# A change to a kernel

A Trainium2 kernel in raw Bass. Each change is traced through the code before it is run; then its result is given, and at the end why.

## The inputs

From the reference program:

~~~python
kernel_name = 'mk_sandwich_d2_jaxref_r8_0720e9'
~~~

The reference program's inputs, by name, type and shape:

~~~text
L0_attn_h: float32 [2, 512, 256]
L0_attn_wq: float32 [2048, 256]
L0_attn_bq: float32 [2048]
L0_attn_wk: float32 [2048, 256]
L0_attn_bk: float32 [2048]
L0_attn_wv: float32 [2048, 256]
L0_attn_bv: float32 [2048]
L0_attn_wo: float32 [256, 2048]
L0_attn_bo: float32 [256]
L0_attn_ln_g: float32 [256]
L0_attn_ln_b: float32 [256]
L0_ffn_gate_W_packed: int32 [2048, 128]
L0_ffn_gate_scales: float32 [2048, 8]
L0_ffn_up_W_packed: int32 [2048, 128]
L0_ffn_up_scales: float32 [2048, 8]
L0_ffn_down_W_packed: int32 [256, 1024]
L0_ffn_down_scales: float32 [256, 64]
L1_attn_W_qkv: float32 [768, 256]
L1_attn_W_out: float32 [256, 256]
L1_ffn_lut: float32 [16]
L1_ffn_gate_idx: int32 [688, 256]
L1_ffn_up_idx: int32 [688, 256]
L1_ffn_down_idx: int32 [256, 688]
~~~

## The kernel

This version passes the check below. Parts that the changes do not touch are left out, as marked.

~~~python
from contextlib import ExitStack
import concourse.bass as bass
from concourse import mybir
ALU = mybir.AluOpType
ACT = mybir.ActivationFunctionType
AX_X = mybir.AxisListType.X
F32 = mybir.dt.float32
F16 = mybir.dt.float16
BF16 = mybir.dt.bfloat16
FP8 = mybir.dt.float8e4
I32 = mybir.dt.int32
U16 = mybir.dt.uint16
U8 = mybir.dt.uint8
P = 128
B, S, D = 2, 512, 256
TPB = S // P
KC = D // P
HEADS, DK = 16, 128
# ... lines 19 to 28 left out
GROUP = 6
# ... lines 30 to 36 left out
DONE = GROUP + HEADS
POWER_AT = (DONE + 3, DONE + 7)
MLP = 2048
M_TILES = MLP // P
# ... lines 41 to 57 left out
INTER = 688
I_TILES = -(-INTER // P)
LUT = 16
# ... lines 61 to 63 left out
DOWN_COLS = I_TILES * D
HALF = P // 2
REST = INTER - FULL
CHUNKS = tuple((c, min(512, GU_COLS - c)) for c in range(0, GU_COLS, 512)) + tuple(
    (GU_COLS + c, 512) for c in range(0, DOWN_COLS, 512))
# ... lines 69 to 75 stand in the diff
A_UNITS = 2 * B
ROWS_OF = ((0, TPB), (TPB, 2 * TPB), (TPB, TPB + 2), (TPB + 2, 2 * TPB))
RUN1, RUN2, RUN3, RUN4 = 0, M_TILES, B * M_TILES, B * M_TILES + I_TILES
RUN2_HALF = M_TILES // 2
RUN4_HALF = I_TILES // 2
JOINT = (RUN3 + I_TILES - 1, RUN4 + RUN4_HALF - 1, RUN4 + I_TILES - 1)
JOINT_PAIRS = (FULL * 2 // 512, (C_COLS + FULL * 2) // 512)
EVENTS = ((0, 0, "y"), (0, 0, "x"), (0, 1, "y"), (0, 1, "x"), (1, 0, "y"), (1, 0, "x"), (1, 2, "y"), (1, 2, "x"),
          (2, 0, "y"), (2, 0, "x"), (1, 3, "y"), (1, 3, "x"), (2, 2, "y"), (2, 2, "x"), (2, 3, "y"), (2, 3, "x"),
# ... lines 85 to 91 stand in the diff
def sandwich(nc, x_in, per_head, bqT, bkT, bvT, bo, gT, bT, ropes, w1T, packed, scales, codes, lut, out):
    with ExitStack() as ctx:
        def sb(name, shape, dt):
            return ctx.enter_context(nc.sbuf_tensor(name, shape, dt))
        def sem(name):
            return ctx.enter_context(nc.semaphore(name))
        bank = [ctx.enter_context(nc.psum_tensor(f"bank{i}", [P, 512], F32)) for i in range(8)]
        acc_bank, row_bank, proj_bank, o_bank = bank[0:2], bank[2:6], bank[6], bank[7]
# ... lines 100 to 110 left out
        var_eps = sb("var_eps", [P, B * TPB], F32)
        minus_half = sb("minus_half", [P, B * TPB], F32)
# ... lines 113 to 119 stand in the diff
        xTl = sb("xTl", [P, KC, B * S], F16)
        identf = sb("identf", [P, P], F32)
        identb = sb("identb", [P, P], BF16)
        maskb = sb("maskb", [P, P], BF16)
        zerob = sb("zerob", [P, 512], BF16)
# ... lines 125 to 159 left out
        pT = sb("pT", [P, 2, TPB, 2, S], F16)
# ... lines 161 to 173 left out
        side_bank = bank[6:8]
# ... lines 175 to 186 left out
        phi = [prob[:, 1, 2 * i:2 * i + 2, :] for i in range(2)]
        kv, kv_sum, k_sum, num, den, att, ones = [stage[:, i // 2, i % 2 * 512:(i % 2 + 1) * 512] for i in range(7)]
# ... lines 189 to 216 left out
        d_hot = sem("d_hot")
        t_lut = sem("t_lut")
        a_w2 = sem("a_w2")
# ... lines 220 to 228 left out
        t_qkv = sem("t_qkv")
        a_expo = sem("a_expo")
        d_phi = sem("d_phi")
        d_kv = sem("d_kv")
        d_ones = sem("d_ones")
        d_carry = sem("d_carry")
        d_cum = sem("d_cum")
        d_ksum = sem("d_ksum")
# ... lines 237 to 242 stand in the diff
        t_out1 = sem("t_out1")
        g_const = sem("g_const")
# ... lines 245 to 250 left out
        a_y = sem("a_y")
# ... lines 252 to 309 left out
        def lookup(s):
            c0, n = CHUNKS[s // 2]
            rows = slice(s % 2 * HALF, (s % 2 + 1) * HALF)
# ... lines 313 to 321 left out
        def y_halves(phase, part):
            passes = [e[:2] for e in SHIFTED if e[2] == "y"]
            return sum(len(rows_of(q)) // 2 for _, q in passes[:passes.index((phase, part))])
        def x_pass(phase, part):
            return [e[:2] for e in SHIFTED if e[2] == "x"].index((phase, part))
        def turn_bank(phase, b, c):
            return proj_bank if (phase, b) == (1, 0) else side_bank[c]
        def half_bank(phase, u):
            return side_bank[{(2, 1): 1, (3, 1): 1, (2, 3): 1}.get((phase, u), 0)]
        def half_turn(phase, u):
            return B * len(TURNS) + HALF_TURNS.index((phase, u))
        def qkv_bank(u, i):
            return side_bank[((0, 1, 0), (1, 0, 1), (1, 0, 1), (1, 0, 1))[u][i]]
        def out_bank(u):
            return side_bank[(0, 1, 0, 1)[u]]
        def tokens(u):
            return slice(u * UNIT, (u + 1) * UNIT)
        def pieces_of(n):
            if RUN2 <= n < RUN3:
                unit, j = B + (n - RUN2) // RUN2_HALF, (n - RUN2) % RUN2_HALF
            elif n >= RUN4:
# ... lines 343 to 373 left out
        def _(sp):
# ... lines 375 to 429 left out
            for s in range(LOOKUPS):
                if s >= 4:
                    sp.wait_ge(a_idx16, s // 2 - 1)
                c0, n, rows, _, _ = lookup(s)
                for h in range(2):
                    sp.dma_start(idx[h * HALF:(h + 1) * HALF, s % 4, 0:n], codes[rows, c0:c0 + n]).then_inc(s_idx[s % 4], 16)
            for part in (0, 2, 3):
                rows = row_slice(part)
# ... lines 438 to 441 left out
        def _(pool):
# ... lines 443 to 467 left out
            def rotate(u):
# ... lines 469 to 478 left out
                if u - 2 in RESIDUAL_STEPS:
                    pool.wait_ge(g_res, RESIDUAL_STEPS.index(u - 2) + 1)
                for w, part in enumerate((low, high)[0:1 if u == 0 else 2]):
                    pool.tensor_tensor(rr[low, w, :], cos_a[part], sin_b[part], ALU.subtract)
                    pool.tensor_tensor(rr[high, w, :], cos_b[part], sin_a[part], ALU.add).then_inc(g_rot, 1)
# ... lines 484 to 500 left out
            def scaled(j):
# ... lines 502 to 504 left out
                for c in range(NIBBLES):
                    code = bits_of(j // 2)[:, c, j % 2, :].bitcast(FP8)
                    pool.tensor_tensor(w32[j % 3][:, c, :], code, scl[:, j % 4, :], ALU.mult).then_inc(g_w32, 1)
            def low_inter(n):
# ... lines 509 to 513 left out
                if joint is not None:
                    pool.wait_ge(g_il, n)
                    if own is not None:
                        last.then_inc(g_own, 1)
                        pool.wait_ge(g_own, 1 + (n == JOINT[-1]))
# ... lines 519 to 522 left out
            def clear_pads(pair):
                pool.wait_ge(a_w2, 2 * pair + 2)
                o = pair // 3 * C_COLS + 2 * FULL
                for w in (wh[3], wl[3]):
                    pads = w[:, o:o + P].rearrange("p (i n) -> p i n", n=HALF)[:, :, REST:HALF]
# ... lines 528 to 538 stand in the diff
                n, rows = event(phase, part, what), row_slice(part)
                scale = 1.0 if what == "x" or (phase, part) in COPIED else ATT1_SCALE if phase == 2 else FFN_SCALE
                pool.wait_ge(d_var, n + 1)
                pool.tensor_scalar(var_eps[:, rows], mv[:, rows, 1], LN_EPS / scale ** 2, None, ALU.add).then_inc(g_var, 1)
                pool.wait_ge(g_var, n + 1)
                pool.tensor_tensor(rstd[:, rows], var_eps[:, rows], minus_half[:, rows], ALU.pow).then_inc(g_rstd, 1)
                pool.wait_ge(g_rstd, n + 1)
            def low_att(u):
                pool.wait_ge(a_atth, u + 1)
                if u >= 2:
                    pool.wait_ge(t_out1, u - 1)
                pool.tensor_tensor(attl[u % 2], att, atth[u % 2], ALU.subtract).then_inc(g_attl, 1)
# ... lines 551 to 565 left out
            for m in range(M_TILES):
# ... lines 567 to 579 left out
                if m == 9:
                    rstd_of(1, 2, "x")
                if m == 10:
                    rstd_of(2, 0, "y")
                if m == 11:
                    rstd_of(2, 0, "x")
# ... lines 586 to 613 stand in the diff
                    rstd_of(3, 2, "y")
            rstd_of(3, 3, "y")
        @block.scalar
        def _(act):
# ... lines 618 to 621 left out
            def std0_of(i, b, eps, scale=1.0):
                act.wait_ge(d_var0, place(b) + 1)
                act.activation(std0[:, i, :], mv0[:, b, :, 1], ACT.Sqrt, bias=eps[:, 0:1], scale=scale).then_inc(a_std0, 1)
# ... lines 625 to 641 left out
            def normal_y(phase, part):
                act.wait_ge(d_shift, SHIFTED.index((phase, part, "y")) + 1)
                for i, last in enumerate(normal(part, [nrm[:, t, :] for t in rows_of(part)], sums_of(phase, part))):
                    if i % 2:
                        last.then_inc(a_y, 1)
            def normal_x(phase, part):
                act.wait_ge(d_shift, SHIFTED.index((phase, part, "x")) + 1)
                normal(part, [nrm[:, t, :] for t in rows_of(part)], [x[:, t, :] for t in rows_of(part)])[-1].then_inc(a_nrm, 1)
# ... lines 650 to 653 left out
            def high_w(j):
                act.wait_ge(s_w[j % 4], 16 * (j // 4 + 1))
                last = act.activation(w_high(j), stage[:, j % 4, :], ACT.Copy, scale=W_SCALE)
# ... lines 657 to 665 stand in the diff
            high_w(1)
            std0_of(2 + FIRST, FIRST, eps_ln)
# ... lines 668 to 702 left out
            def step(s):
# ... lines 704 to 715 left out
                    high_qk(s + 1, 1)
# ... lines 717 to 723 stand in the diff
                    normal_x0(*X0_NORM_AT[s])
                if s in X0_TURN_AT:
                    high_xT0(OTHER, (X0_TURN_AT[s],))
                if s == DONE + 4:
                    normal_y(0, 0)
# ... lines 729 to 744 left out
            def high_xT(phase, b, cs=range(KC)):
                for c in cs:
                    act.wait_ge(t_xT, TURNS.index((phase, b)) * KC + c + 1)
                    act.activation(xTh[:, c, b * S:(b + 1) * S], turn_bank(phase, b, c)[:, :], ACT.Copy, scale=X_SCALE).then_inc(a_xTh, 1)
            def high_half(phase, u):
                act.wait_ge(t_xT, half_turn(phase, u) + 1)
                act.activation(xTh[:, :, tokens(u)], half_bank(phase, u)[:, :].rearrange("p (c n) -> p c n", n=UNIT),
                               ACT.Copy, scale=X_SCALE).then_inc(a_xTh, 1)
            def to_idx16(pair):
# ... lines 754 to 759 left out
                if pair >= 2:
                    act.wait_ge(d_hot, 2 * (pair - 1))
# ... lines 762 to 768 stand in the diff
                act.wait_ge(t_gate, n + 1)
                if n >= 2:
                    act.wait_ge(d_inter, n - 1)
                act.activation(gel[0:rows, n % 2, :], G_bank[n % 2][0:rows, :], func,
                               scale=1 / (X_SCALE * W_SCALE)).then_inc(a_gelu, 1)
            def gated(n, func, rows=P, between=lambda: None):
                if n:
                    gate_of(n, func, rows)
                between()
                act.wait_ge(d_inter, n + 1)
                if n >= 2:
# ... lines 780 to 785 stand in the diff
                        act.wait_ge(d_phi, 2 * (u - 1) + w + 1)
                    act.activation(pos[:, w, :], qkv_bank(u, w)[:, :], ACT.Relu, scale=1 / (X_SCALE * W_SCALE))
                    act.activation(expo[:, w, :], qkv_bank(u, w)[:, :], ACT.Exp, scale=1 / (X_SCALE * W_SCALE)).then_inc(a_expo, 1)
            def high_att(u):
                act.wait_ge(d_att, u + 1)
                if u >= 2:
                    act.wait_ge(t_out1, u - 1)
                act.activation(atth[u % 2], att, ACT.Copy).then_inc(a_atth, 1)
# ... lines 794 to 817 left out
            def weights_of_pair(pair):
                for s in range(2 * pair, 2 * pair + 2):
                    looked_up(s)
# ... lines 821 to 852 left out
            for m in range(M_TILES):
# ... lines 854 to 863 left out
                if m == 11:
                    normal_y(2, 0)
                if m == 12:
                    exponents(2)
                    normal_x(2, 0)
                if m == 13:
# ... lines 870 to 894 stand in the diff
                for h in range(2):
                    dve.memset(entry[h * HALF:(h + 1) * HALF, e:e + 1], float(2 * e + h)).then_inc(d_entry, 1)
            dve.wait_ge(d_entry, LUT)
            def spread_of(phase, part, what, src):
                n = event(phase, part, what)
                for t, rows in zip(rows_of(part), src):
                    last = dve.bn_stats(stats[:, t, :], rows)
                last.then_inc(d_bn, 1)
                gathered(phase, part, what)
# ... lines 904 to 918 left out
            def shifted(phase, part, what):
                n, rows = event(phase, part, what), row_slice(part)
                dve.wait_ge(g_rstd, n + 1)
                dve.scalar_tensor_tensor(out=shift[:, rows], in0=mv[:, rows, 0], scalar=-1.0, in1=rstd[:, rows],
                                         op0=ALU.mult, op1=ALU.mult).then_inc(d_shift, 1)
# ... lines 924 to 938 left out
            def first_norm():
                dve.wait_ge(a_std0, 1)
                dve.reciprocal(rstd0[:, 0, :], std0[:, 0, :]).then_inc(d_rstd0, 1)
# ... lines 942 to 947 left out
            def other_norms():
                dve.wait_ge(a_std0, 4)
                dve.reciprocal(rstd0[:, 1:4, :], std0[:, 1:4, :]).then_inc(d_rstd0, 1)
# ... lines 951 to 1114 left out
            def block_out(phase, part):
                if (phase, part) in COPIED:
                    return row_tiles(nrm, part)
                return [row_tile(side_bank if phase == 2 else acc_bank, t) for t in rows_of(part)]
            def take_sums(phase, part, scale):
# ... lines 1120 to 1126 left out
                dve.wait_ge(d_acc, SUMS.index((phase, part)) + 1)
            def joined(phase, part):
                rows = row_slice(part)
                dve.tensor_tensor(x[:, rows, :], x[:, rows, :], nrm[:, rows, :], ALU.add).then_inc(d_x, 1)
            def add(phase, part):
                dve.wait_ge(g_rstd, event(phase, part, "y") + 1)
                if (phase, part) in COPIED:
                    normalised(part, row_tiles(nrm, part), row_tiles(nrm, part)).then_inc(d_y, 1)
                    dve.wait_ge(d_y, 1)
                else:
                    normalised(part, row_tiles(nrm, part), block_out(phase, part)).then_inc(d_acc, 1)
                    dve.wait_ge(d_acc, SUMS.index((phase, part)) + 1)
                joined(phase, part)
            def added(phase, part):
                dve.wait_ge(a_y, y_halves(phase, part) + len(rows_of(part)) // 2)
                joined(phase, part)
            def spread_of_x(phase, part):
                dve.wait_ge(d_x, ADDS.index((phase, part)) + 1)
                spread_of(phase, part, "x", row_tiles(x, part))
            def norm(phase, part):
                dve.wait_ge(g_rstd, event(phase, part, "x") + 1)
                normalised(part, row_tiles(nrm, part), row_tiles(x, part)).then_inc(d_nrm, 1)
            def attention_sums(b):
                dve.wait_ge(t_op, UNITS if b == FIRST else DONE)
                dve.wait_ge(g_res, B * TPB)
                take_sums(0, b, 1 / (P_SCALE * W_SCALE))
            def low_fp4(j):
                w, cols = q_piece(j)
                dve.wait_ge(a_fh, j + 1)
                dve.scalar_tensor_tensor(out=fl[w][:, :, cols], in0=w32[j % 3][:, :, :], scalar=W_SCALE * FP4_AS_FP8,
                                         in1=fh[w][:, :, cols], op0=ALU.mult, op1=ALU.subtract).then_inc(d_fl, 1)
            def low_xT(phase, b, cs=range(KC)):
                for c in cs:
                    dve.wait_ge(a_xTh, TURNS.index((phase, b)) * KC + c + 1)
                    dve.scalar_tensor_tensor(out=xTl[:, c, b * S:(b + 1) * S], in0=turn_bank(phase, b, c)[:, :], scalar=X_SCALE,
                                             in1=xTh[:, c, b * S:(b + 1) * S],
                                             op0=ALU.mult, op1=ALU.subtract).then_inc(d_xTl, 1)
            def low_half(phase, u):
                dve.wait_ge(a_xTh, half_turn(phase, u) + 1)
                dve.scalar_tensor_tensor(out=xTl[:, :, tokens(u)],
                                         in0=half_bank(phase, u)[:, :].rearrange("p (c n) -> p c n", n=UNIT), scalar=X_SCALE,
                                         in1=xTh[:, :, tokens(u)], op0=ALU.mult, op1=ALU.subtract).then_inc(d_xTl, 1)
            def lut_halves():
                dve.wait_ge(s_lut, 16)
                dve.wait_ge(g_twice, 1)
                for h in range(2):
                    rows = slice(h * HALF, (h + 1) * HALF)
# ... lines 1174 to 1179 left out
            def entries_hit(pair, part):
                n = CHUNKS[pair][1]
                if part == 0:
                    dve.wait_ge(a_idx16, pair + 1)
# ... lines 1184 to 1190 stand in the diff
            def product_of(n):
                dve.wait_ge(a_gelu, n + 1)
# ... lines 1193 to 1205 left out
            def feature(u, w):
                dve.wait_ge(a_expo, 2 * u + w + 1)
                if u >= 2:
                    dve.wait_ge(g_num, u - 1)
                dve.scalar_tensor_tensor(out=phi[u % 2][:, w, :], in0=expo[:, w, :], scalar=1.0, in1=pos[:, w, :],
                                         op0=ALU.min, op1=ALU.add).then_inc(d_phi, 1)
            def weighted(u):
                dve.wait_ge(t_qkv, 3 * u + 3)
                dve.wait_ge(d_phi, 2 * u + 1)
# ... lines 1215 to 1241 stand in the diff
                dve.tensor_tensor(att, num, den, ALU.mult).then_inc(d_att, 1)
            for s in STEPS:
                step(s)
                if s in POWER_AT:
                    unpacked(POWER_AT.index(s))
# ... lines 1247 to 1264 left out
            for m in range(M_TILES):
# ... lines 1266 to 1283 left out
                if m == 12:
                    dve.memset(ones[:, 0:UNIT], 1.0).then_inc(d_ones, 1)
                    dve.memset(ones[:, UNIT:UNIT + 1], 0.0).then_inc(d_ones, 1)
                    dve.memset(ones[:, UNIT + 1:S], 1.0).then_inc(d_ones, 1)
            for m in range(M_TILES):
                product_of(RUN2 + m)
                if m == 0:
                    dve.wait_ge(t_down, RUN2)
# ... lines 1292 to 1301 left out
                if m == 3:
                    low_half(2, 0)
                    low_half(2, 1)
                if m == 4:
                    hits_beside(RUN2 + m)
                if m == 5:
                    dve.wait_ge(d_ones, 3)
# ... lines 1309 to 1327 stand in the diff
                    added(1, 2)
                    spread_of_x(1, 2)
                    entries_hit(HIT_AT[RUN2 + m], 0)
                    shifted(1, 2, "x")
                    entries_hit(HIT_AT[RUN2 + m], 1)
                if m == 10:
                    dve.wait_ge(t_out1, 2)
# ... lines 1335 to 1340 left out
                if m == 12:
                    shifted(2, 0, "x")
                    hits_beside(RUN2 + m)
                if m == 13:
                    feature(2, 0)
                    weighted(2)
                    feature(2, 1)
# ... lines 1348 to 1396 stand in the diff
                if m == 4:
                    add(3, 0)
                    dve.wait_ge(t_down, RUN4 + RUN4_HALF)
                    spread_of(3, 2, "y", block_out(3, 2))
                if m == 5:
                    add(3, 2)
            dve.wait_ge(t_down, RUN4 + I_TILES)
# ... lines 1404 to 1406 left out
        def _(pe):
            def product(dst, lhs, rhs, start, stop, skip=False):
                terms = ((lhs[0], rhs[0]), (lhs[0], rhs[1]), (lhs[1], rhs[0]))
                for i, (l, r) in enumerate(terms):
                    last = pe.matmul(dst, l, r, start=start and i == 0, stop=stop and i == 2, skip_group_check=skip)
                return last
            pe.wait_ge(g_ident, 3)
            def turn_norm0(b, cs=range(KC)):
# ... lines 1415 to 1418 left out
                for c in cs:
                    for t in range(TPB):
                        last = pe.transpose((proj_bank if b == OTHER else T_bank[c])[:, t * P:(t + 1) * P], nrm[:, b * TPB + t, c * P:(c + 1) * P],
                                            identf[:, :])
# ... lines 1423 to 1433 stand in the diff
                    pe.wait_ge(g_wl, by_pool)
                pe.wait_ge(d_wl, by_dve)
            def scores(u, q):
# ... lines 1437 to 1446 left out
                pe.matmul(row_bank[q][:, q * P:n], identb[:, :], maskb[:, :], start=False, stop=True).then_inc(t_S, 1)
            def project(u, w):
# ... lines 1449 to 1459 left out
                for c in range(KC):
                    ws = of_head(h, w, c)
# ... lines 1462 to 1466 left out
            def project_v(u):
# ... lines 1468 to 1472 left out
                for t in range(TPB):
                    for c in range(KC):
                        xs = [a[:, c, b * S + t * P:b * S + (t + 1) * P] for a in (xTh, xTl)]
                        ws = of_head(h, 2, c)
                        last = product(o_bank[:, t * P:(t + 1) * P], xs, ws, c == 0, c == KC - 1)
                last.then_inc(t_v, 1)
            def weigh(u):
# ... lines 1480 to 1483 left out
                for k in range(TPB):
                    vs = [a[:, p, k * P:(k + 1) * P] for a in (vh, vl)]
                    ps = [pT[:, p, k, i, k * P:S] for i in range(2)]
                    last = product(o_bank[:, k * P:S], vs, ps, k == 0, k == TPB - 1)
                last.then_inc(t_pv, 1)
            def out_project(u):
                b, h, p = head(u)
                pe.wait_ge(d_ol, u + 1)
# ... lines 1492 to 1498 stand in the diff
                    for q in range(TPB):
# ... lines 1500 to 1504 left out
                if s in X0_TURN_AT:
                    pe.wait_ge(d_rope, 2 * (s + 2) + 1)
# ... lines 1507 to 1516 stand in the diff
                if s == UNITS:
                    pe.wait_ge(d_xTl, TURNS.index((1, 0)) * KC + 1)
# ... lines 1519 to 1523 left out
                if s == UNITS:
                    pe.wait_ge(d_pl, TPB * UNITS)
                    pe.wait_ge(d_xTl, (TURNS.index((1, 0)) + 1) * KC)
                    gate_up(0, fp4_weights(0), beside_first, 0, (0,))
                if there(s + 2):
# ... lines 1529 to 1537 stand in the diff
                    for t in range(TPB):
                        last = pe.transpose(turn_bank(phase, b, c)[:, t * P:(t + 1) * P], nrm[:, b * TPB + t, cols(c)], identf[:, :])
                    last.then_inc(t_xT, 1)
            def turn_half(phase, u):
                if u == 3:
                    pe.wait_ge(d_nrm, phase - 1)
                else:
                    pe.wait_ge(a_nrm, x_pass(phase - 1, u if u >= B else 0) + 1)
                for c in range(KC):
                    for t in range(2):
                        last = pe.transpose(half_bank(phase, u)[:, c * UNIT + t * P:c * UNIT + (t + 1) * P],
                                            nrm[:, 2 * u + t, c * P:(c + 1) * P], identf[:, :])
                last.then_inc(t_xT, 1)
            def turned_half(phase, u):
                pe.wait_ge(d_xTl, half_turn(phase, u) + 1)
            def x_parts(tokens, c):
                return [a[:, c, tokens] for a in (xTh, xTl)]
            def even_odd(c):
                return slice(c, D, NIBBLES)
# ... lines 1557 to 1571 stand in the diff
                    o = (w * FT + f) * P
                    for c in range(KC):
                        last = product(qkv_bank(u, i)[:, f * UNIT:(f + 1) * UNIT], [a[:, c, o:o + P] for a in (w1h, w1l)],
                                       x_parts(tokens(u), c), c == 0, c == KC - 1)
                last.then_inc(t_qkv, 1)
            def out_project1(u):
                pe.wait_ge(g_attl, u + 1)
                for t in range(2):
                    for f in range(FT):
                        o = f * UNIT + t * P
                        ws = [a[:, f, 3 * D:4 * D] for a in (w1h, w1l)]
                        last = product(out_bank(u)[:, t * D:(t + 1) * D], [a[u % 2][:, o:o + P] for a in (atth, attl)], ws,
                                       f == 0, f == FT - 1)
                last.then_inc(t_out1, 1)
            def gate_up(n, weights, beside, k, ws=(0, 1)):
                tiles, columns, _ = pieces_of(n)
                width = S // len(tiles)
                for w in ws:
                    banks, done = ((G_bank, t_gate), (U_bank, t_up))[w]
                    if n >= 2:
                        pe.wait_ge(d_inter if w or n - 2 in JOINT else a_gelu, n - 1)
                    own = [(i, m) for i, m in enumerate(tiles) if w == 0 or n not in JOINT or m < I_TILES - 1]
                    for i, m in own:
                        for c in range(KC):
                            last = product(banks[n % 2][:, i * width:(i + 1) * width], weights(w, m, c),
                                           x_parts(columns, c), c == 0, c == KC - 1)
# ... lines 1598 to 1603 stand in the diff
                pe.wait_ge(g_il, n + 1)
                for i, m in enumerate(tiles):
                    ws = weights(2, m, 0)
                    for j, t in enumerate(row_tiles):
# ... lines 1608 to 1614 stand in the diff
                    last = pe.matmul(to, both, w, start=False, stop=False, skip_group_check=True)
                return last
            def last_down(n, weights):
                tiles, _, row_tiles = pieces_of(n)
                for hidden, terms, ready in ((ih, (0, 1), a_ih), (il, (0,), g_il)):
                    pe.wait_ge(ready, n + 1)
                    for i, m in enumerate(tiles):
                        ws = weights(2, m, 0)
                        for j, t in enumerate(row_tiles):
                            o = i * UNIT + j * P
                            to = acc_bank[t // 2 % 2][:, t % 2 * D:t % 2 * D + D]
# ... lines 1626 to 1639 left out
            def table_weights(b):
                def weights(w, m, c):
# ... lines 1642 to 1644 left out
                    if b == 0 and m % 2 == 0:
                        pe.wait_ge(a_w2, 2 * (GATE_PAIRS + m // 2 + 1))
# ... lines 1647 to 1654 left out
            def beside_second(k):
                if k in (1, 3, 5, 7):
                    look_up(2 + k // 2)
                if k == 8:
                    pe.wait_ge(a_w2, 12)
# ... lines 1660 to 1666 left out
                if k == 11:
                    pe.wait_ge(a_expo, 1)
                    project1(0, 2)
                if k == 12:
                    pe.wait_ge(a_expo, 2)
                    project1(1, 0)
                if k == 13:
                    pe.wait_ge(d_kv, 1)
                    project1(1, 1)
                if k == 14:
                    pe.wait_ge(a_expo, 3)
                    project1(1, 2)
                if k == 17:
                    pe.wait_ge(a_expo, 4)
                    pe.wait_ge(d_kv, 2)
                    look_up(6)
                if k == 19:
                    pe.wait_ge(a_w2, 14)
# ... lines 1685 to 1687 left out
                if k == 25:
                    pe.wait_ge(a_y, y_halves(2, 0) + 2)
# ... lines 1690 to 1694 left out
                if k == 27:
                    pe.wait_ge(a_expo, 5)
                    project1(2, 2)
                if k == 28:
                    pe.wait_ge(a_expo, 6)
                    turn_half(3, 0)
# ... lines 1701 to 1735 stand in the diff
                if m:
# ... lines 1737 to 1743 stand in the diff
            for m in range(M_TILES):
# ... lines 1745 to 1754 stand in the diff
            pe.wait_ge(g_pads, 2 * len(JOINT_PAIRS))
            for m in range(I_TILES):
                gate_up(RUN3 + m, table_weights(0), beside_third, 2 * m)
# ... lines 1758 to 1765 stand in the diff
                    turned_half(3, 3)
# ... lines 1767 to 1775 stand in the diff
    import numpy as np
# ... lines 1777 to 1793 left out
    def by_hidden(w):
        rows = w.shape[0]
# ... lines 1796 to 1823 left out
~~~

## The check

Each version is built for the chip and then run in the instruction-level simulator with its race detector on. The run must end, and the outputs must be finite and agree with the reference within bounds. A version can fail by a data race, a semaphore race, a deadlock, NaN or inf, wrong values, a read of memory that it has not written, or a refusal by the build. The simulator fills memory that was never written with NaN and refuses most reads of bytes that still belong to an earlier tile.

## Change 1, to the kernel above

~~~diff
--- before.py
+++ after.py
@@ -69,7 +69,7 @@
 PAIRS = len(CHUNKS)
 LOOKUPS = 2 * PAIRS
 HIT_AT = {12: 0, 13: 1, 14: 2, 15: 3, 16: 4, 18: 5, 20: 6, 25: 7, 28: 8}
-LOOKED_UP_AT = {14: 0, 15: 1, 16: 2, 17: 3, 18: 4, 19: 5, 24: 6, 31: 7, 32: 8}
+LOOKED_UP_AT = {14: 0, 15: 1, 16: 2, 17: 3, 18: 4, 19: 5, 24: 6, 32: 7, 33: 8}
 CODES_AT = {9: 0, 11: 1, 13: 2, 14: 3, 15: 4, 16: 5, 19: 6, 21: 7, 26: 8}
 GATE_PAIRS = -(-GU_COLS // 512)
 UNIT = S // 2
@@ -85,7 +85,7 @@
           (3, 0, "y"), (3, 2, "y"), (3, 3, "y"))
 SHIFTED = tuple(e for e in EVENTS if e[:2] in ((0, 0), (0, 1), (1, 0), (1, 2), (2, 0), (2, 2)))
 COPIED = ((0, 0), (0, 1), (3, 0))
-SUMS = ((0, 0), (0, 1), (1, 3), (3, 0), (2, 3), (3, 2), (3, 3))
+SUMS = ((0, 0), (0, 1), (1, 3), (2, 3), (3, 0), (3, 2), (3, 3))
 ADDS = ((0, 1), (1, 0), (1, 2), (2, 0), (1, 3), (2, 2), (2, 3), (3, 0), (3, 2), (3, 3))
 TURNS = ((0, 0), (0, 1), (1, 0), (1, 1))
 HALF_TURNS = ((2, 0), (2, 1), (2, 2), (3, 0), (3, 1), (2, 3), (3, 2), (3, 3))
@@ -113,7 +113,7 @@
         rstd = sb("rstd", [P, B * TPB], F32)
         shift = sb("shift", [P, B * TPB], F32)
         eps_ln = sb("eps_ln", [P, 1], F32)
-        unread = sb("unread", [P, 1], F32)
+        unread = sb("unread", [P, 5], F32)
         xT = sb("xT", [P, 2, S], F32)
         stage = sb("stage", [P, 4, W_COLS], F32)
         xTh = sb("xTh", [P, KC, B * S], F16)
@@ -237,6 +237,7 @@
         g_den = sem("g_den")
         g_num = sem("g_num")
         d_den = sem("d_den")
+        d_weights = sem("d_weights")
         d_att = sem("d_att")
         a_atth = sem("a_atth")
         g_attl = sem("g_attl")
@@ -528,11 +529,12 @@
                     pool.memset(pads, 0.0).then_inc(g_pads, 1)
             def weights_of(u):
                 rows = phi[u % 2][:, 1, :]
-                pool.wait_ge(d_ksum, u + 1)
                 pool.wait_ge(d_phi, 2 * u + 2)
                 if u:
                     pool.wait_ge(d_att, u)
-                pool.tensor_tensor(den, rows, k_sum, ALU.mult).then_inc(g_den, 1)
+                if u < 2:
+                    pool.wait_ge(d_ksum, u + 1)
+                    pool.tensor_tensor(den, rows, k_sum, ALU.mult).then_inc(g_den, 1)
                 pool.wait_ge(d_cum, u + 1)
                 pool.tensor_tensor(num, rows, kv_sum, ALU.mult).then_inc(g_num, 1)
             def rstd_of(phase, part, what):
@@ -586,28 +588,27 @@
                 if m == 6:
                     for pair in JOINT_PAIRS:
                         clear_pads(pair)
-                if m == 14:
+                if m == 15:
                     weights_of(2)
             for m in range(I_TILES):
-                if m == 0:
+                if m == 1:
                     low_att(2)
+                if m == 2:
+                    weights_of(3)
+                    rstd_of(2, 2, "y")
+                if m == 3:
+                    low_att(3)
+                if m == 5:
+                    rstd_of(2, 3, "x")
                 low_inter(RUN3 + m)
                 if m == 0:
                     rstd_of(1, 3, "y")
                     rstd_of(1, 3, "x")
-                if m == 1:
-                    rstd_of(2, 2, "y")
-                if m == 2:
+                if m == 3:
                     rstd_of(2, 2, "x")
-                if m == 3:
-                    weights_of(3)
-                if m == 5:
-                    low_att(3)
+                    rstd_of(2, 3, "y")
             for m in range(I_TILES):
                 low_inter(RUN4 + m)
-                if m == 0:
-                    rstd_of(2, 3, "y")
-                    rstd_of(2, 3, "x")
                 if m == 3:
                     rstd_of(3, 0, "y")
                 if m == 4:
@@ -657,9 +658,9 @@
                 if j >= HEADS:
                     last = act.activation(stage[:, j % 4, :], stage[:, j % 4, :], ACT.Copy, scale=W_SCALE)
                 last.then_inc(a_wh, 1)
-            def table(func):
-                act.activation(unread[:, :], eps_ln[:, :], func)
-            table(ACT.Sqrt)
+            def table(func, i):
+                act.activation(unread[:, i:i + 1], eps_ln[:, :], func)
+            table(ACT.Sqrt, 0)
             std0_of(0, FIRST, eps_twice, 1.0 + LN_EPS)
             high_w(0)
             high_xT0(FIRST)
@@ -717,7 +718,7 @@
                 if s == -1:
                     std0_of(1, OTHER, eps_twice, 1.0 + LN_EPS)
                     std0_of(2 + OTHER, OTHER, eps_ln)
-                    table(ACT.Exp)
+                    table(ACT.Exp, 1)
                 for j in LOWS_AT.get(s + 1, ()):
                     high_w(j)
                 if s in X0_NORM_AT:
@@ -762,7 +763,7 @@
                 act.activation(idx16[pair % 2][:, :, 0:n], idx[:, s:s + 2, 0:n], ACT.Copy).then_inc(a_idx16, 1)
             def looked_up(s):
                 c0, n, rows, w_h, w_l = lookup(s)
-                act.wait_ge(t_lut, s // 2 + 1)
+                act.wait_ge(t_lut, s + 1)
                 act.activation(w_h, side_bank[1 - s % 2][0:HALF, 0:n], ACT.Copy)
                 act.activation(w_l, side_bank[1 - s % 2][HALF:P, 0:n], ACT.Copy).then_inc(a_w2, 1)
             def gate_of(n, func, rows=P):
@@ -780,6 +781,8 @@
                     act.wait_ge(t_down, n - 1)
                 act.activation(ih[n % 2][0:rows, :], inter[0:rows, n % 2, :], ACT.Copy).then_inc(a_ih, 1)
             def exponents(u):
+                if u == 3:
+                    table(ACT.Exp, 3)
                 for w in range(2):
                     act.wait_ge(t_qkv, 3 * u + w + 1)
                     if u:
@@ -870,25 +873,27 @@
                     high_half(3, 0)
                     high_half(3, 1)
             def between_third(m):
+                if m == 1:
+                    high_half(2, 3)
+                    high_att(2)
                 if m == 3:
-                    exponents(3)
+                    normal_y(2, 2)
+                    high_att(3)
+                if m == 4:
+                    normal_x(2, 2)
                 if m == 5:
-                    high_att(3)
+                    high_half(3, 2)
+            table(ACT.Silu, 2)
             for m in range(I_TILES):
-                if m == 0:
-                    high_att(2)
                 gated(RUN3 + m, ACT.Silu, i_rows(m), lambda: between_third(m))
                 if m == 0:
                     weights_of_pair(LOOKED_UP_AT[RUN3])
-                if m == 2:
-                    high_half(2, 3)
-                    normal_y(2, 2)
-                if m == 3:
-                    normal_x(2, 2)
-                if m == 4:
-                    high_half(3, 2)
+                    weights_of_pair(LOOKED_UP_AT[RUN3 + 1])
+                if m == 1:
+                    exponents(3)
+                    table(ACT.Silu, 2)
             for m in range(I_TILES):
-                gated(RUN4 + m, ACT.Silu, P, lambda: high_half(3, 3) if m == 2 else None)
+                gated(RUN4 + m, ACT.Silu, P, lambda: high_half(3, 3) if m == 1 else None)
         @block.vector
         def _(dve):
             for e in range(LUT // 2):
@@ -1184,7 +1189,7 @@
                     if pair == 0:
                         dve.wait_ge(d_fl, Q_PIECES)
                 if pair >= 2:
-                    dve.wait_ge(t_lut, pair - 1)
+                    dve.wait_ge(t_lut, 2 * (pair - 1))
                 for e in range(4 * part, 4 * part + 4):
                     last = dve.tensor_scalar(hot[pair % 2][e][:, :, 0:n], idx16[pair % 2][:, :, 0:n], entry[:, e:e + 1], None, ALU.is_equal)
                 last.then_inc(d_hot, 1)
@@ -1215,27 +1220,42 @@
                 dve.scalar_tensor_tensor(out=kv, in0=qkv_bank(u, 2)[:, :], scalar=ATT_SCALE / (X_SCALE * W_SCALE),
                                          in1=phi[u % 2][:, 0, :], op0=ALU.mult, op1=ALU.mult).then_inc(d_kv, 1)
                 dve.wait_ge(d_kv, u + 1)
-            def running_sums(u):
+            def key_sums(u):
                 keys = phi[u % 2][:, 0, :]
                 if u % 2:
                     dve.wait_ge(d_ksum, u)
                     dve.tensor_tensor(keys[:, firsts], keys[:, firsts], k_sum[:, lasts], ALU.add).then_inc(d_carry, 1)
+                    dve.wait_ge(d_carry, u)
+                if u == 3:
+                    dve.wait_ge(d_weights, 1)
+                elif u:
+                    dve.wait_ge(g_den, u)
+                dve.tensor_tensor_scan(k_sum, ones, keys, 0.0, ALU.mult, ALU.add).then_inc(d_ksum, 1)
+            def value_sums(u):
+                if u % 2:
                     dve.wait_ge(d_cum, u)
                     dve.tensor_tensor(kv[:, firsts], kv[:, firsts], kv_sum[:, lasts], ALU.add).then_inc(d_carry, 1)
                     dve.wait_ge(d_carry, u + 1)
                 if u:
-                    dve.wait_ge(g_den, u)
-                dve.tensor_tensor_scan(k_sum, ones, keys, 0.0, ALU.mult, ALU.add).then_inc(d_ksum, 1)
-                if u:
                     dve.wait_ge(g_num, u)
                 dve.tensor_tensor_scan(kv_sum, ones, kv, 0.0, ALU.mult, ALU.add).then_inc(d_cum, 1)
-            def inverted(u):
-                dve.wait_ge(g_den, u + 1)
+            def weights_of(u):
+                dve.wait_ge(d_ksum, u + 1)
+                dve.wait_ge(d_phi, 2 * u + 2)
+                dve.wait_ge(d_att, u)
+                dve.tensor_tensor(den, phi[u % 2][:, 1, :], k_sum, ALU.mult).then_inc(d_weights, 1)
+            def guarded(u):
+                if u < 2:
+                    dve.wait_ge(g_den, u + 1)
+                else:
+                    dve.wait_ge(d_weights, u - 1)
                 dve.tensor_scalar(den, den, CUM_EPS, None, ALU.add).then_inc(d_den, 1)
-                dve.wait_ge(d_den, 2 * u + 1)
-                dve.reciprocal(den, den).then_inc(d_den, 1)
+                dve.wait_ge(d_den, 3 * u + 1)
+            def inverted(u, half):
+                part = den[:, half * UNIT:(half + 1) * UNIT]
+                dve.reciprocal(part, part).then_inc(d_den, 1)
             def attend(u):
-                dve.wait_ge(d_den, 2 * u + 2)
+                dve.wait_ge(d_den, 3 * u + 3)
                 dve.wait_ge(g_num, u + 1)
                 if u:
                     dve.wait_ge(g_attl, u)
@@ -1309,19 +1329,25 @@
                     feature(0, 0)
                     weighted(0)
                     feature(0, 1)
-                    running_sums(0)
+                    key_sums(0)
+                    value_sums(0)
                 if m == 6:
                     feature(1, 0)
-                    inverted(0)
+                    guarded(0)
+                    for half in range(2):
+                        inverted(0, half)
                     attend(0)
                     feature(1, 1)
                 if m == 7:
                     weighted(1)
-                    running_sums(1)
+                    key_sums(1)
+                    value_sums(1)
                 if m == 8:
                     dve.wait_ge(t_down, RUN2 + RUN2_HALF)
                     spread_of(1, 2, "y", block_out(1, 2))
-                    inverted(1)
+                    guarded(1)
+                    for half in range(2):
+                        inverted(1, half)
                     attend(1)
                     shifted(1, 2, "y")
                 if m == 9:
@@ -1348,49 +1374,55 @@
                     low_half(3, 0)
                     low_half(3, 1)
                 if m == 14:
-                    running_sums(2)
+                    key_sums(2)
+                    weights_of(2)
                 if m == 15:
-                    inverted(2)
-                    attend(2)
+                    guarded(2)
+                    inverted(2, 0)
+                    value_sums(2)
             for m in range(I_TILES):
-                if m == 3:
-                    feature(3, 0)
                 product_of(RUN3 + m)
                 if m == 0:
                     dve.wait_ge(t_down, RUN3)
                     spread_of(1, 3, "y", block_out(1, 3))
+                    inverted(2, 1)
                     add(1, 3)
                     spread_of_x(1, 3)
+                    attend(2)
+                    norm(1, 3)
+                    low_half(2, 3)
                 if m == 1:
-                    norm(1, 3)
+                    feature(3, 0)
+                    key_sums(3)
+                    weighted(3)
+                    feature(3, 1)
+                    weights_of(3)
+                    guarded(3)
+                    value_sums(3)
                     dve.wait_ge(t_out1, 3)
                     spread_of(2, 2, "y", block_out(2, 2))
                 if m == 2:
+                    inverted(3, 0)
                     shifted(2, 2, "y")
-                    low_half(2, 3)
+                    inverted(3, 1)
+                    attend(3)
+                if m == 3:
                     added(2, 2)
                     spread_of_x(2, 2)
                     shifted(2, 2, "x")
-                if m == 3:
-                    feature(3, 1)
-                    weighted(3)
-                    running_sums(3)
+                    dve.wait_ge(t_out1, 4)
+                    spread_of(2, 3, "y", block_out(2, 3))
                 if m == 4:
-                    inverted(3)
+                    add(2, 3)
+                    spread_of_x(2, 3)
                     low_half(3, 2)
-                    attend(3)
+                if m == 5:
+                    norm(2, 3)
             for m in range(I_TILES):
                 product_of(RUN4 + m)
                 if m == 0:
-                    dve.wait_ge(t_out1, 4)
-                    spread_of(2, 3, "y", block_out(2, 3))
                     dve.wait_ge(t_down, RUN4)
                     take_sums(3, 0, FFN_SCALE)
-                    add(2, 3)
-                    spread_of_x(2, 3)
-                if m == 1:
-                    norm(2, 3)
-                if m == 2:
                     low_half(3, 3)
                 if m == 3:
                     spread_of(3, 0, "y", block_out(3, 0))
@@ -1423,11 +1455,11 @@
                     last.then_inc(t_xT, 1)
             def keep_warm(n):
                 with pe.Fori(0, n):
-                    for _ in range(4):
+                    for _ in range(2):
                         pe.matmul(S_bank[1][:, :], identb[:, :], zerob[:, :], start=True, stop=True)
-            keep_warm(4)
+            keep_warm(8)
             turn_norm0(FIRST)
-            keep_warm(1)
+            keep_warm(3)
             def lows_done(j):
                 by_dve, by_pool = lows_before(j + 1)
                 if by_pool:
@@ -1492,7 +1524,8 @@
                 for t in range(TPB):
                     os_ = [a[:, p, t * P:(t + 1) * P] for a in (oh, ol)]
                     ws = of_head(h, 3)
-                    last = product(acc_bank[t // 2][:, t % 2 * D:t % 2 * D + D], os_, ws, False, False, skip=True)
+                    opens = u in (0, GROUP, DONE) and t % 2 == 0
+                    last = product(acc_bank[t // 2][:, t % 2 * D:t % 2 * D + D], os_, ws, opens, False, skip=True)
                 last.then_inc(t_op, 1)
             def step(s):
                 if there(s):
@@ -1507,10 +1540,8 @@
                     turn_norm0(OTHER, (X0_TURN_AT[s],))
                 if s == GROUP + 2:
                     pe.wait_ge(d_part, 1)
-                    open_sums()
                 if s == DONE + 2:
                     pe.wait_ge(d_acc, 1)
-                    open_sums()
                 if s == UNITS - 1:
                     pe.wait_ge(d_rope, 2 * UNITS)
                     turn_norm(1, 0, even_odd, (0,))
@@ -1529,9 +1560,6 @@
                     project(s + 2, 1)
                 if there(s - 1):
                     weigh(s - 1)
-            def open_sums(banks=acc_bank):
-                for a in banks:
-                    pe.matmul(a[:, :], identb[:, :], zerob[:, :], start=True, stop=False, skip_group_check=True)
             def turn_norm(phase, b, cols, cs=range(KC)):
                 pe.wait_ge(a_nrm, x_pass(phase - 1, b) + 1)
                 for c in cs:
@@ -1557,15 +1585,17 @@
             def look_up(pair):
                 pe.wait_ge(a_lut, LUT // 2)
                 if pair:
-                    pe.wait_ge(a_w2, 2 * pair)
+                    pe.wait_ge(a_w2, 2 * pair - 1)
                 n = CHUNKS[pair][1]
-                for e in range(LUT // 2):
-                    if e % 4 == 0:
-                        pe.wait_ge(d_hot, 2 * pair + e // 4 + 1)
-                    for i in range(2):
+                for i in range(2):
+                    for e in range(LUT // 2):
+                        if e % 4 == 0:
+                            pe.wait_ge(d_hot, 2 * pair + e // 4 + 1)
                         last = pe.matmul(side_bank[1 - i][:, 0:n], spread[:, e, :], hot[pair % 2][e][:, i, 0:n],
                                          start=e == 0, stop=e == LUT // 2 - 1)
-                last.then_inc(t_lut, 1)
+                    last.then_inc(t_lut, 1)
+                    if i == 0 and pair:
+                        pe.wait_ge(a_w2, 2 * pair)
             def project1(u, i):
                 w = (1, 0, 2)[i]
                 for f in range(FT):
@@ -1598,6 +1628,10 @@
                     if own:
                         last.then_inc(done, 1)
                     beside(k + w)
+            def opens_sum(n, i, t):
+                of_unit = n - RUN2 if RUN2 <= n < RUN3 else n - RUN4
+                first = of_unit % (RUN2_HALF if n < RUN3 else RUN4_HALF) == 0 if of_unit >= 0 else n in (RUN1, RUN3)
+                return first and i == 0 and t % 2 == 0
             def down(n, weights):
                 tiles, _, row_tiles = pieces_of(n)
                 width = S // len(tiles)
@@ -1608,7 +1642,7 @@
                         o = i * width + j * P
                         hs = [a[n % 2][:, o:o + P] for a in (ih, il)]
                         to = acc_bank[t // 2 % 2][:, t % 2 * D:t % 2 * D + D]
-                        last = joint_product(to, hs[0], ws) if n in JOINT and m == I_TILES - 1 else product(to, hs, ws, False, False, skip=True)
+                        last = joint_product(to, hs[0], ws) if n in JOINT and m == I_TILES - 1 else product(to, hs, ws, opens_sum(n, i, t), False, skip=True)
                 last.then_inc(t_down, 1)
             def joint_product(to, both, ws):
                 for w in ws:
@@ -1701,35 +1735,28 @@
                 if k == 29:
                     pe.wait_ge(d_kv, 3)
                     turn_half(3, 1)
-                if k == 31:
-                    turned_half(3, 1)
-                    look_up(7)
             def beside_third(k):
-                if k == 1:
-                    look_up(8)
+                if k == 2:
+                    pe.wait_ge(a_w2, LOOKUPS - 1)
+                    turn_half(2, 3)
                 if k == 3:
-                    pe.wait_ge(a_w2, LOOKUPS)
-                    out_project1(2)
-                if k == 5:
-                    turn_half(2, 3)
-                if k == 6:
                     turned_half(2, 3)
                     project1(3, 0)
-                    pe.wait_ge(a_y, y_halves(2, 2) + 1)
+                    pe.wait_ge(a_w2, LOOKUPS)
                     project1(3, 1)
-                if k == 7:
                     pe.wait_ge(a_expo, 7)
                     project1(3, 2)
-                if k == 9:
+                if k == 4:
                     pe.wait_ge(a_expo, 8)
+                    out_project1(2)
+                if k == 8:
+                    pe.wait_ge(d_kv, 4)
+                    out_project1(3)
+                if k == 10:
                     turn_half(3, 2)
             def beside_fourth(k):
-                if k == 1:
-                    pe.wait_ge(d_kv, 4)
-                    out_project1(3)
-                if k == 5:
+                if k == 3:
                     turn_half(3, 3)
-            open_sums()
             for s in STEPS:
                 step(s)
             for m in range(M_TILES):
@@ -1737,7 +1764,6 @@
                     gate_up(RUN1 + m, fp4_weights(0), beside_first, 2 * m)
                 if m == 1:
                     pe.wait_ge(d_acc, SUMS.index((0, 1)) + 1)
-                    open_sums()
                 if m:
                     down(RUN1 + m - 1, fp4_weights(0))
             pe.wait_ge(g_wl, lows_before(W_PIECES)[1])
@@ -1745,10 +1771,8 @@
                 gate_up(RUN2 + m, fp4_weights(1), beside_second, 2 * m)
                 if m == 1:
                     pe.wait_ge(a_y, y_halves(1, 0) + 1)
-                    open_sums(acc_bank[0:1])
                 if m == 1 + RUN2_HALF:
                     pe.wait_ge(a_y, y_halves(1, 0) + 2)
-                    open_sums(acc_bank[1:2])
                 down(RUN2 + m - 1, fp4_weights(m > 0))
             turned_half(3, 1)
             pe.wait_ge(a_w2, 2 * GATE_PAIRS)
@@ -1758,8 +1782,10 @@
                 if m == 1:
                     pe.wait_ge(a_y, y_halves(1, 2) + 1)
                     pe.wait_ge(d_acc, SUMS.index((1, 3)) + 1)
-                    open_sums()
                 down(RUN3 + m - 1, table_weights(0) if m else fp4_weights(1))
+                if m == 0:
+                    look_up(7)
+                    look_up(8)
             turned_half(3, 2)
             for m in range(I_TILES):
                 if m == RUN4_HALF:
@@ -1767,9 +1793,6 @@
                 gate_up(RUN4 + m, table_weights(1), beside_fourth, 2 * m)
                 if m == 1:
                     pe.wait_ge(d_acc, SUMS.index((3, 0)) + 1)
-                    open_sums(acc_bank[0:1])
-                if m == 1 + RUN4_HALF:
-                    open_sums(acc_bank[1:2])
                 down(RUN4 + m - 1, table_weights(m > 0))
             last_down(RUN4 + I_TILES - 1, table_weights(1))
 def kernel(**inputs):
~~~

### Trace

**Step 1. Hunks in order.**
- `LOOKED_UP_AT`: pairs 7 and 8 move from 31, 32 to 32, 33.
- `SUMS`: (2,3) now precedes (3,0), which changes `d_acc` targets.
- `unread` grows to [P,5] (16 bytes more) and `table` gets a column index.
- New semaphore `d_weights`. Pool `weights_of` does the `den` product only for u < 2.
- Pool: `weights_of`, `low_att` and `rstd_of` move across RUN2 to RUN4.
- ACT: `looked_up` waits for `t_lut` s+1. Extra table calls. `exponents(3)`, `high_att`, `high_half` and the norms move.
- DVE: the hot wait doubles. `running_sums` splits into `key_sums` and `value_sums`. New DVE `weights_of`. `inverted` splits into `guarded` and two halves. The RUN3 and RUN4 schedules change.
- PE: `keep_warm` counts. `open_sums` is removed in favour of `opens` and `opens_sum`. `look_up` runs half by half. The `beside_*` work moves.

**Step 2. Do the accumulators open correctly?** In `out_project`, `opens = u in (0, GROUP, DONE) and t % 2 == 0`, and `product` uses start only on term 0. t=0 opens bank 0 and t=2 opens bank 1. Trainium skill, "PSUM — Partial Sum Buffer": a start matmul clears the bits of the whole 2 KiB bank for its quadrants, and later matmuls without start overwrite where bits are clear. So t=1 overwrites columns D to 2D on its first term, then adds.
For `opens_sum`: RUN1=0, RUN2=16, RUN3=32, I_TILES=6, RUN4=38, RUN4_HALF=3. n=0 and n=32 give a negative `of_unit` and membership, so true. n=16 and 24 give 0 modulo 8. n=38 and 41 give 0 modulo 3. n=20 gives 4, false. The joint pieces 37, 40 and 43 never open. The `d_acc` and `a_y` waits that guarded the old opening stay in place. Sound.

**Step 3. `d_acc` order.** DVE increments for (0,0), (0,1), (1,3), then (2,3) at RUN3 m=4, then (3,0) at RUN4 m=0. The new tuple gives (2,3) target 4 and (3,0) target 5, in agreement.

**Step 4. Lookup banks.** `looked_up(s)` reads `side_bank[1 - s % 2]`. For pair 8, i=0 writes bank 1 after `a_w2` ≥ 15, which covers s=14. i=1 writes bank 0 after ≥ 16, which covers s=15. ACT for s=16 waits for 17, and that increment follows i=0. Hot slot reuse waits for `2 * (pair - 1)`, which equals both increments of pair-2. The lookups of 7 and 8 come after `turned_half(3, 1)`. Closed by those waits.

**Step 5. Side banks in RUN3.** k=2 waits for `a_w2` 17, so bank 1 is read out, and `turn_half(2, 3)` writes it. k=3: `turned_half(2, 3)`, then `project1(3, 0)` to bank 1. `a_w2` 18, then `project1(3, 1)` to bank 0. `a_expo` 7, then `project1(3, 2)` to bank 1. k=4: `a_expo` 8, then `out_project1(2)` to bank 0. k=8: `d_kv` 4, then `out_project1(3)` to bank 1. k=10: bank 0 again, after `a_nrm` for (2,2), which follows the ACT reads. DVE's statistics of it precede the shift that ACT waits for. Ordered.

**Step 6. Can it deadlock?** PE at k=2 needs `norm(1, 3)`: DVE m=0 needs `t_down` 32 (down(31), in PE m=0) and Pool's two `rstd_of` after `low_inter(32)`. Both are available. `exponents(3)` follows `gated(33)`, whose `d_inter` 34 needs `t_up` 34, incremented before `beside(3)`. PE can therefore sit at `a_expo` 7 while ACT reaches it. DVE m=1 ends on `t_out1` 3, given at k=4 after `g_attl` 3. Pool gives that at m=1 before `low_inter(33)`, from `high_att(2)`. DVE m=4 `low_half(3, 2)` needs PE k=10, whose gate half needs only `a_gelu` 36, and ACT's `high_half(3, 2)` after `gate_of(37)`, which needs `d_inter` 36. RUN4 m=0 `low_half(3, 3)` needs k=3 with `d_inter` 38, already reached. No cycle appears.

**Step 7. `d_den` and `d_carry` counts.** Each unit adds 1+2 to `d_den`: waits 3u+1 and 3u+3 give 7 and 9 for u=2, 10 and 12 for u=3. `d_carry`: u=1 gives 1 then 2, u=3 gives 3 then 4, matching waits u and u+1. `d_weights` becomes 1 at u=2 and 2 at u=3, matching `u - 1`. For u=3 `k_sum` is overwritten after `d_weights` 1, its last reader.

**Step 8. Do the split sums keep the dataflow?** `key_sums` takes `keys = phi[u % 2][:, 0, :]` and for odd u writes in place: `dve.tensor_tensor(keys[:, firsts], keys[:, firsts], k_sum[:, lasts], ALU.add)`. `weighted(u)` reads the same bytes: `in1=phi[u % 2][:, 0, :]`, producing `kv`. Does every odd unit run `weighted` first?
- u=1: m=7 runs `weighted(1)`, `key_sums(1)`, `value_sums(1)`. Correct.
- u=0 and u=2 have no carry, so their order is harmless.
- u=3: RUN3 m=1 runs `feature(3, 0)`, `key_sums(3)`, `weighted(3)`. The carry is in the keys before `kv` is formed.

The old order was `weighted(3)` then `running_sums(3)`. Nothing rewrites phi plane 0 in between: `feature(3, 1)` writes plane 1 and comes later.

**Step 9. Size of the error.** `kv` at the `firsts` columns of unit 3 becomes v·(k + K), where K is unit 2's key sum over 256 tokens. Features are min(exp,1)+relu, all positive, so K is of the order of a hundred or more. `value_sums(3)` then spreads v_first·K over the whole half by the scan. `den` is correct and of the order of K plus further keys, so every token of unit 3 gains a term of about v_first·K/(K+…), order v itself. The right quotient is a weighted mean of v, normally much smaller. The output goes through a layer norm in `add(2, 3)`, so it is not damped by scale. Rows 6 and 7 (last half of batch 1) come out wrong.

**Step 10. Is it also a race?** `key_sums` waits for `d_carry` 3 before the scan, and `weighted(3)` follows on the same engine. The read is ordered after the write, so it sees the altered value deterministically. All values stay finite, and the denominator is positive.

**Step 11. Remaining places.** `table` writes column 2 with Silu twice, and ACT's wait for `d_inter` 33 between the two, which DVE raises after `a_gelu` 33, covers the first write. `keep_warm` totals 16 and 6 matmuls into a bank it used before. `attend(2)` waits for both reciprocal halves. Pool's `num` product keeps its `d_phi` and `d_cum` waits.

**Step 12. Weighing.** The moved waits, banks and counts hold in the printed lines. One fault is certain on every schedule: unit 3's carry enters the keys before `weighted(3)` reads them. The run should end, with finite output disagreeing with the reference in the second half of batch 1.

Verdict before the run: it gives wrong values (chance of passing: 4 in 100).

### Result

The version failed with a data race.

~~~text
RaceCondition: Single-core race (core 0)
READ(pT) without proper synchronization with prior op WRITE(pT) which is DVE instruction #877, but this READ is only synchronized with DVE instructions through #876.
Prior Instruction I-4457 : DVE TensorScalarPtr wait:S[g_num]>=2 out=[dt.float32@pT_set+3072:[[4096, 128], [1, 512]]] in=[dt.float32@pT_set+1024:[[4096, 128], [1, 512]], 1, dt.float32@pT_set:[[4096, 128], [1, 512]]] op0=AluOpType.min reverse0=False op1=AluOpType.add reverse1=False apply_transpose=False is_tensor_scalar_addr=False is_scalar_tensor_tensor=True is_tensor_tensor_scan=False negate_second_output=False  update:S[d_phi]++1
Current Instruction I-4459 : DVE TensorTensor wait:S[d_ksum]>=3 out=[dt.float32@pT_set+3072:[[4096, 128], [256, 2]]] in=[dt.float32@pT_set+3072:[[4096, 128], [256, 2]], dt.float32@stage_set+1279:[[4096, 128], [256, 2]]] op=AluOpType.add  update:S[d_carry]++1
~~~

## Trying a fix

Step 8 named the fault: in RUN3, `key_sums(3)` precedes `weighted(3)`. Step 10 missed the message's race: `feature(3, 0)` is write #877 and `key_sums(3)`'s carry reads it, synchronized only through #876. Calling `weighted(3)` first supplies its `d_phi` ≥ 7 wait and preserves unaltered keys for `kv`.

~~~diff
--- before.py
+++ after.py
@@ -1394,6 +1394,6 @@
                 if m == 1:
                     feature(3, 0)
+                    weighted(3)
                     key_sums(3)
-                    weighted(3)
                     feature(3, 1)
                     weights_of(3)
~~~

`weighted(3)` waits for `d_phi` 7 and, after its product, for `d_kv` 4, so the carry reads finished keys and alters them only after `kv` is formed. Its `t_qkv` 12 is given after `a_expo` 7, which `feature(3, 0)` needs anyway, so no waiting cycle appears. No count or size changes. The remaining risk is a second fault in the rearranged schedule, including its left-out lines. Chance of passing: 88 in 100.

The patched version passed the check.

The run confirms that the patched order passes the whole check; the patched version was not run on a chip. The swap cures the fault: it orders the carry after the feature write and lets `kv` read unaltered keys. It gives up running `key_sums(3)` before `t_qkv` reaches 12. `key_sums` still has no `d_phi` wait of its own, so the calls for u=0, 2 and 3 rely on an earlier `weighted`. The size of the value error in Step 9 was not run.

## Why change 1 failed

The rule comes from the Trainium skill, "VectorE: DVE Perf Modes": the DRAIN does not make a same-engine read after write safe. The detector asks for a wait that covers the write's completion, on the writer's semaphore or on that of a later instruction ordered after it, or for an explicit drain. `key_sums(3)` waits first for `d_ksum`, raised by `key_sums(2)` before the write, which proves nothing about it. Before the change, `weighted(3)` with its `d_phi` wait ran ahead of `running_sums(3)`.

On a chip the effect is unclear. The tensor case measured there is stale in the writer's last columns. This add reads two columns 256 apart, likely 0 and 256, away from the tail.

The trace in hindsight. Step 10 went wrong. It asked about a race but looked only at the carry against the scan and against `weighted(3)`. The first read in `key_sums(3)`, of what `feature(3, 0)` had just written, was never tested. The printed code shows it: `feature` increments `d_phi`, and `key_sums` waits for `d_ksum`, `d_carry`, `g_den` or `d_weights` but never for `d_phi`. Step 8 quoted the swapped calls yet followed only the values. Its remark that the order is harmless for u=0 and u=2 holds for the values alone: their scan also reads what `feature` wrote and relies on the `d_phi` wait in `weighted`. Step 7 names the wrong last reader of `k_sum`: the carry add of `key_sums(3)` reads it after the product that raises `d_weights` to 1, and the `d_carry` 3 wait covers that read. Step 12's claim that the moved waits hold is therefore false, and so is its forecast that the run would end with finite, wrong output: the race detector stopped it.

The value fault of Steps 8 and 9 follows from the code, but the race stopped the check first, so its size is not run. The patched version does not have it, since `weighted(3)` now comes before `key_sums(3)`.

To carry over. When two helpers on VectorE swap places, list the waits inside the one that used to run first and check that the other does not rely on them for a read of a just-written operand. On VectorE, same-engine order does not replace a wait or an explicit drain.
